# A change to a kernel

A Trainium2 kernel in raw Bass. Each change is traced through the code before it is run; then its result is given, and at the end why.

## The inputs

From the reference program:

~~~python
kernel_name = 'mk_conv_seq_d2_conv_nchw512_r2_c64233'
~~~

The reference program's inputs, by name, type and shape:

~~~text
x: float32 [8, 256, 48, 48]
L0_conv_Wk: float32 [256, 256]
L0_conv_bk: float32 [256]
L0_conv_Wq: float32 [256, 256]
L0_conv_bq: float32 [256]
L0_conv_Wv: float32 [256, 256]
L0_conv_bv: float32 [256]
L0_conv_Wp: float32 [256, 256]
L0_conv_bp: float32 [256]
L1_conv_w_qkv: float32 [768, 256]
L1_conv_w_dw: float32 [768, 1, 5, 5]
L1_conv_w_pw: float32 [96, 8, 8]
L1_conv_w_proj: float32 [256, 512]
L1_conv_bn_gamma: float32 [256]
L1_conv_bn_beta: float32 [256]
~~~

## The kernel

This version passes the check below. Parts that the changes do not touch are left out, as marked.

~~~python
from contextlib import ExitStack
import concourse.bass as bass
from concourse import mybir
from concourse.alu_op_type import AluOpType as ALU
ACT = mybir.ActivationFunctionType
F32 = mybir.dt.float32
F32R = mybir.dt.float32r
AX = mybir.AxisListType
P = 128
NIMG, C, H, W = 8, 256, 48, 48
HW = H * W
CT = C // P
CHUNK = 8 * W
NCH = HW // CHUNK
HEADS0, HD0 = 8, 32
PAIR = 2 * P
NPAIR = HW // PAIR
DIM, SCALE5, PAD = 8, 5, 2
HP, WP = H + 2 * PAD, W + 2 * PAD
NU = 6
PARTS = (1, 2, 1, 2, 0, 0)
HALVES = (0, 0, 1, 1, 0, 1)
EPS_ATT, EPS_BN = 1e-15, 1e-5
DY_PE = 3
NSH = 4
HALF = H // 2
RROWS = HALF + DY_PE - 1
DVE_TAPS = [(dy, dx) for dy in range(SCALE5) for dx in range(SCALE5) if not (dy < DY_PE and dx < NSH)]
NT = len(DVE_TAPS)
DG, AG = 10, HW // (2 * P)
DFIRST = PAD * WP - (DG * 2 * P - H * WP) // 2
assert DFIRST >= 0 and DFIRST + DG * 2 * P <= HP * WP and DFIRST + DG * 2 * P >= (PAD + H) * WP
PRODUCTS = ((0, 0, 0), (0, 1, 0), (2, 0, 1), (2, 1, 1))
SEG = (0, DG, DG + AG, 2 * DG + AG)
NTR = 2 * (DG + AG)
def slot_of(product):
    _, source, half = PRODUCTS[product]
    return 2 * source + half
def wait_count(eng, sem, value):
    if isinstance(value, int) and value <= 0:
        return
    eng.wait_ge(sem, value)
def settle(eng, value):
    return value if isinstance(value, int) else eng.snap(value)
def image_of(array, i):
    return array[i] if isinstance(i, int) else array[bass.ds(i, 1)].rearrange("o p c t -> p (o c) t")
def phase_l0(nc, dram, sem):
    with ExitStack() as ctx:
        def sb(name, shape, dtype=F32):
            return ctx.enter_context(nc.sbuf_tensor(name, shape, dtype))
        def ps(name, shape):
            return ctx.enter_context(nc.psum_tensor(name, shape, F32))
# ... lines 53 to 82 left out
        def ebank(n):
            return ep[:, n % 2, :].rearrange("p (t c) -> p t c", t=2)
# ... lines 85 to 92 left out
        NW = 6
        NE = 2 * NPAIR
        NK = CT * NCH
        PIECES = 4
        PIECE = HW // PIECES
        def piece(array, par, s):
            return array[:, par, :, s * PIECE:(s + 1) * PIECE]
        def split_input(eng, par, it):
            eng.wait_ge(x_in[1 - par], (it + 1 + par) * 16)
            return 1 - par
        block = ctx.enter_context(nc.Block())
        @block.sync
        def _(sp):
            for par in range(2):
                sp.dma_start(xs[:, par], dram["x"][par]).then_inc(x_in[par], 16)
                if par == 0:
                    for dst, name in ((wkqv, "wkqv"), (wp, "wp"), (bqv, "bqv"), (bkp, "bkp"),
                                      (ident, "ident"), (mask32, "mask32")):
                        sp.dma_start(dst[:], dram[name]).then_inc(w_in, 16)
            with sp.Fori(0, NIMG // 2 - 1) as it:
                for par in range(2):
                    written = sp.snap((2 * it + par + 1) * NPAIR)
                    stored = sp.snap((it + 1) * 16)
                    here = sp.snap(2 * it + par)
                    there = sp.snap(2 * it + par + 2)
                    sp.wait_ge(x1_done, written)
                    sp.dma_start(image_of(dram["x1"], here),
                                 xs[:, par]).then_inc(x_out[par], 16)
                    sp.wait_ge(x_out[par], stored)
                    sp.dma_start(xs[:, par], image_of(dram["x"], there)).then_inc(x_in[par], 16)
            for par in range(2):
                n = NIMG - 2 + par
                sp.wait_ge(x1_done, (n + 1) * NPAIR)
                sp.dma_start(dram["x1"][n], xs[:, par]).then_inc(x_out[par], 16)
            for par in range(2):
                sp.wait_ge(x_out[par], 16 * NIMG // 2)
# ... lines 129 to 133 left out
            def product3(out, left, right, start, stop):
                (lhi, llo), (rhi, rlo) = left, right
                nc.tensor.matmul(out, lhi, rhi, start=start, stop=False, skip_group_check=True)
                nc.tensor.matmul(out, lhi, rlo, start=False, stop=False, skip_group_check=True)
                return nc.tensor.matmul(out, llo, rhi, start=False, stop=stop, skip_group_check=True)
            def image(n, par):
                def x_part(kc, first, size):
                    return tuple(x[:, par, kc, first:first + size] for x in (xhi, xlo))
                def w_part(kc, first, size):
                    return tuple(w[:, kc, first:first + size] for w in (whi, wlo))
# ... lines 144 to 240 left out
        def _(act):
            act.wait_ge(w_in, 16 * NW)
            nc.scalar.copy(whi[:], wkqv[:]).then_inc(w_hi, 1)
            def high(par, s):
                nc.scalar.copy(piece(xhi, par, s), piece(xs, par, s)).then_inc(hi_ready, 1)
            act.wait_ge(x_in[0], 16)
            for s in range(PIECES):
                high(0, s)
            def image(n, par, it, nxt):
                def exponentials(g):
                    act.wait_ge(e_filled, n * NE + g + 1)
                    wait_count(act, ctx_step, n * NPAIR + g - 1)
                    nc.scalar.copy(ekT[:, g % 2], ebank(g)).then_inc(e_freed, 1)
                def exp_q(g):
                    act.wait_ge(q_shifted, n * NPAIR + g + 1)
                    nc.scalar.activation(qs[:, g], qs[:, g], ACT.Exp).then_inc(q_exp, 1)
                wait_count(act, e_filled, n * NE)
                for g in range(NK):
                    m, c = g // NCH, g % NCH
                    act.wait_ge(k_filled, n * NK + g + 1)
                    nc.scalar.activation(keys[:, m, c * CHUNK:(c + 1) * CHUNK], kx[:, (g + 1) % 2, :CHUNK],
                                         ACT.Identity, bias=bkp[:, 0, m:m + 1]).then_inc(k_freed, 1)
                wait_count(act, rk_ready, n)
                for m in range(CT):
                    act.wait_ge(nmax_ready, n * CT + m + 1)
                    nc.scalar.activation(keys[:, m, :], keys[:, m, :], ACT.Exp, bias=nmax[:, m:m + 1],
                                         accum_out=ksum[:, m:m + 1]).then_inc(exp_done, 1)
                for g in range(NPAIR):
                    if g >= 2:
                        exponentials(g - 2)
                    exp_q(g)
                    if nxt and 5 <= g < 5 + PIECES:
                        if g == 5:
                            wait_count(act, qv_filled, n * NPAIR)
                        high(split_input(act, par, it), g - 5)
                for g in range(NPAIR - 2, NPAIR):
                    exponentials(g)
                act.wait_ge(m_filled, n + 1)
                act.wait_ge(rk_ready, n + 1)
                wait_count(act, mtlo_ready, n)
                wait_count(act, x_filled, n * NPAIR)
                for h in range(CT):
                    last = nc.scalar.activation(mt[:, h], kx[:, 1, h * C:(h + 1) * C], ACT.Copy, scale=rk[:, h:h + 1])
                last.then_inc(mt_ready, 1)
                act.wait_ge(mt_ready, n + 1)
                nc.scalar.copy(mthi[:], mt[:]).then_inc(mthi_ready, 1)
                for g in range(NPAIR):
                    act.wait_ge(e_filled, n * NE + NPAIR + g + 1)
                    wait_count(act, x_filled, n * NPAIR + (g - 1 if g >= 2 else 0))
                    nc.scalar.copy(qnhi[:, g % 2], ebank(NPAIR + g)).then_inc(e_freed, 1)
            for par in range(2):
                image(par, par, 0, True)
            with act.Fori(1, NIMG // 2 - 1) as it:
                for par in range(2):
                    image(2 * it + par, par, it, True)
            for par in range(2):
                image(NIMG - 2 + par, par, NIMG // 2 - 1, par == 0)
        @block.gpsimd
        def _(pool):
            def image(n):
                for g in range(NPAIR):
                    pool.wait_ge(q_recip, n * NPAIR + g + 1)
                    qh = qs[:, g].rearrange("p t h d -> p (t h) d")
                    nc.gpsimd.tensor_tensor(qh, qh, qrc[:, g % 2].rearrange("p (h o) -> p h o", o=1).to_broadcast(
                        [P, 2 * HEADS0, HD0]), ALU.mult).then_inc(q_ready, 1)
            image(0)
            with pool.Fori(1, NIMG) as n:
                image(n)
        @block.vector
        def _(dve):
# ... lines 311 to 313 left out
            def low(n, par, s):
                dve.wait_ge(hi_ready, n * PIECES + s + 1)
                nc.vector.tensor_tensor(piece(xlo, par, s), piece(xs, par, s), piece(xhi, par, s).bitcast(F32),
                                        ALU.subtract).then_inc(lo_ready, 1)
            for s in range(PIECES):
                low(0, 0, s)
            def image(n, par, nxt):
                def values(g):
                    dve.wait_ge(qv_filled, n * NPAIR + g + 1)
# ... lines 323 to 345 left out
                def low_q(g):
                    dve.wait_ge(e_freed, n * NE + NPAIR + g + 1)
                    wait_count(dve, x_filled, n * NPAIR + (g - 1 if g >= 2 else 0))
                    nc.vector.tensor_tensor(qnlo[:, g % 2], ebank(NPAIR + g), qnhi[:, g % 2].bitcast(F32),
                                            ALU.subtract).then_inc(qnlo_ready, 1)
# ... lines 351 to 359 left out
                for m in range(CT):
                    dve.wait_ge(k_freed, n * NK + (m + 1) * NCH)
                    nc.vector.tensor_reduce(nmax[:, m:m + 1], keys[:, m, :], AX.X, ALU.max,
                                            negate=True).then_inc(nmax_ready, 1)
                for g in range(NPAIR):
                    values(g)
# ... lines 366 to 392 left out
def phase_l1(nc, dram, sem, bnst):
    with ExitStack() as ctx:
        def sb(name, shape, dtype=F32):
            return ctx.enter_context(nc.sbuf_tensor(name, shape, dtype))
        def ps(name, shape):
            return ctx.enter_context(nc.psum_tensor(name, shape, F32))
# ... lines 399 to 430 left out
        (w_in, x_in, zeroed, ones_set, w4_ready, pj_filled, pj_freed, rep_in0, rep_in1, tap_done,
         cv_filled, cv_freed, tr_filled, tr_freed, vk_step, vk_freed,
         vkm_ready, dsel_ready, sa_filled, sa_freed, sb_filled, sb_freed, den_filled, den_freed, r_ready,
         bc_filled, bc_freed, rhi_ready, rlo_ready, spread_ready, y_filled, y_freed, bn_done, y_out) = (
            sem(f"l1_{n}") for n in (
                "w_in x_in zeroed ones_set w4_ready pj_filled pj_freed rep_in0 rep_in1 tap_done "
                "cv_filled cv_freed tr_filled tr_freed vk_step vk_freed "
                "vkm_ready dsel_ready sa_filled sa_freed sb_filled sb_freed den_filled den_freed r_ready "
                "bc_filled bc_freed rhi_ready rlo_ready spread_ready y_filled y_freed bn_done y_out").split())
        rep_in = (rep_in0, rep_in1)
        NW = 10
        NDEN = NCH // 2
        BETWEEN = ((0, 1), (2, 3), (4,), (5,), (6,), (7,), (8, 9))
        def padded(b):
            return qpad[:, b, 0:HP * WP].rearrange("p (r c) -> p r c", r=HP)
        def bc_bank(j):
            return (pj if j < 2 else cv)[:, j % 2]
        def y_bank(k):
            return (tr if k % 4 < 2 else cv)[:, k % 2]
        def unit_at(i, u):
            return (i, u) if u < NU else (i + 1, u - NU)
        block = ctx.enter_context(nc.Block())
        @block.sync
        def _(sp):
            sp.dma_start(x1[:], dram["x1"][0]).then_inc(x_in, 16)
            for dst, name in ((wqkv, "wqkv"), (wproj, "wproj"), (pwbd, "pwbd"), (dws, "dws"), (pw4, "pw4"),
                              (dw4, "dw4"), (ident, "ident"), (mask8, "mask8"), (headsel, "headsel"),
                              (acc[:, 0, 0:8 * P].rearrange("p (c j h) -> p c j h", c=2, j=4), "spread")):
                sp.dma_start(dst if name == "spread" else dst[:], dram[name]).then_inc(w_in, 16)
            def image(i, nxt):
                for u in range(NU):
                    v_proj = settle(sp, i * (NU * NCH) + (u + 1) * NCH)
                    v_half = [settle(sp, (NU * i + u - 1) * NCH + 3 * (h + 1))
                              for h in range(2)]
                    if u == 3:
                        v_y = settle(sp, 2 * NCH * i)
                        at = settle(sp, i - 1)
                        if not isinstance(i, int) or i > 0:
                            sp.wait_ge(y_freed, v_y)
                            store_y(at)
                    if u == NU - 1 and nxt:
                        v_x = settle(sp, i * (NU * NCH) + NU * NCH)
                        at = settle(sp, i + 1)
                        sp.wait_ge(pj_filled, v_x)
                        sp.dma_start(x1[:], image_of(dram["x1"], at)).then_inc(x_in, 16)
                    sp.wait_ge(pj_freed, v_proj)
                    for h in range(2):
                        wait_count(sp, cv_filled, v_half[h])
                        for b in range(4):
                            for s in range(NSH):
                                first = h * HALF * WP + s
                                sp.dma_start(rep[32 * s:32 * s + 32, h, b, :],
                                             qpad[32 * b:32 * b + 32, u % 2, first:first + RROWS * WP]
                                             ).then_inc(rep_in[h], 16)
            def store_y(at):
                sp.dma_start(image_of(dram["y"], at), q[:, 0:2, :]).then_inc(y_out, 16)
            image(0, True)
            with sp.Fori(1, NIMG - 1) as i:
                image(i, True)
            image(NIMG - 1, False)
            sp.wait_ge(y_freed, 2 * NCH * NIMG)
            store_y(NIMG - 1)
            sp.wait_ge(y_out, 16 * NIMG)
        @block.tensor
        def _(pe):
            pe.wait_ge(w_in, 16 * NW)
            pe.wait_ge(w4_ready, 1)
            pe.wait_ge(spread_ready, 1)
            def project(i, u):
                if u == 0:
                    pe.wait_ge(x_in, 16 * i + 16)
                for c in range(NCH):
                    g = i * (NU * NCH) + u * NCH + c
                    wait_count(pe, pj_freed, g - 1)
                    if u == 2 and c == 0:
                        wait_count(pe, bc_freed, 4 * NCH * i)
                    for kc in range(CT):
                        mm = nc.tensor.matmul(pj[:, c % 2, :CHUNK], wqkv[:, kc, u, :],
                                              x1[:, kc, c * CHUNK:(c + 1) * CHUNK],
                                              start=(kc == 0), stop=(kc == CT - 1))
                    mm.then_inc(pj_filled, 1)
            def convolve(i, u):
                for c in range(NCH):
                    half, row = c // (NCH // 2), 8 * (c % (NCH // 2))
                    if c % (NCH // 2) == 0:
                        pe.wait_ge(rep_in[half], (i * NU + u + 1) * (16 * 16))
                    wait_count(pe, cv_freed, i * (NU * NCH) + u * NCH + c - 1)
                    if u == 0 and c == 0:
                        wait_count(pe, bc_freed, 4 * NCH * i)
                    if u == 1 and c == 0:
                        wait_count(pe, y_freed, 2 * NCH * i)
                    if c == 0:
                        pe.wait_ge(tap_done, (i * NU + u + 1) * NT)
                    for b in range(4):
                        taps = rep[:, half, b, :].rearrange("p (r c) -> p r c", c=WP)
                        for dy in range(DY_PE):
                            nc.tensor.matmul(cv[32 * b:32 * b + 32, c % 2, :CHUNK], w4[:, 4 * u + b, dy, :],
                                             taps[:, row + dy:row + dy + 8, 0:W],
                                             start=(dy == 0), stop=False, skip_group_check=True)
                    mm = nc.tensor.matmul(cv[:, c % 2, :CHUNK], pwbd[:, u, :], acc[:, u % 2, c * CHUNK:(c + 1) * CHUNK],
                                          start=False, stop=True, skip_group_check=True)
                    mm.then_inc(cv_filled, 1)
            def product(i, p, groups):
                u, source, half = PRODUCTS[p]
                last = (DG if source == 0 else AG) - 1
                base = i * NTR + SEG[p]
                def step(g):
                    pe.wait_ge(tr_freed, base + g + 1)
                    if g == 0:
                        wait_count(pe, vk_freed, i * 4 + p)
                        pe.wait_ge(ones_set, 1)
                    for t in range(2):
                        mm = nc.tensor.matmul(vk[:, 0:P + 1], kT[:, g % 2, t, :], vT[:, g % 2, t, :],
                                              start=(g == 0 and t == 0), stop=(g == last and t == 1))
                    mm.then_inc(vk_step, 1)
                for g in groups:
                    if g == 0 and source == 0:
                        pe.wait_ge(pj_freed, i * (NU * NCH) + (u + 2) * NCH)
                    if g == 0 and source == 1:
                        pe.wait_ge(cv_freed, i * (NU * NCH) + (u + 2) * NCH)
                    wait_count(pe, tr_freed, base + (g - 1 if g >= 2 else 0))
                    if g == 0 and p:
                        wait_count(pe, y_freed, 2 * NCH * i)
                    for t in range(2):
                        for kv in range(2):
                            if source == 0:
                                first = DFIRST + (2 * g + t) * P
                                src = qpad[:, kv, first:first + P]
                            else:
                                src = kva[:, kv, (2 * g + t) * P:(2 * g + t + 1) * P]
                            mm = nc.tensor.transpose(tr[:, g % 2, (2 * kv + t) * P:(2 * kv + t + 1) * P], src, ident[:])
                    mm.then_inc(tr_filled, 1)
                    if g >= 1:
                        step(g - 1)
                    if g == last:
                        step(g)
            def turn_product(i, p):
                pe.wait_ge(vkm_ready, 4 * i + p + 1)
                wait_count(pe, sb_freed, 4 * i + p)
                nc.tensor.transpose(ao[:, 0:P], vkm[:, p % 2, :], ident[:]).then_inc(sa_filled, 1)
            def project_product(i, p):
                pe.wait_ge(sa_freed, 4 * i + p + 1)
                nc.tensor.matmul(ao[:, P:P + C], vkmT[:, p % 2, :], wproj[:, slot_of(p), :],
                                 start=True, stop=True, skip_group_check=True).then_inc(sb_filled, 1)
            def denominators(i, d):
                if d == 0:
                    pe.wait_ge(sb_freed, 4 * i + 4)
                    pe.wait_ge(dsel_ready, 4 * i + 4)
                    pe.wait_ge(cv_freed, (i + 1) * NU * NCH)
                else:
                    pe.wait_ge(den_freed, i * NDEN + d)
                for j in range(4):
                    for e in range(2):
                        c = 2 * d + e
                        mm = nc.tensor.matmul(ao[32 * j:32 * j + 32, 0:CHUNK], dsel[:, j, e, :],
                                              q[:, j, c * CHUNK:(c + 1) * CHUNK], start=(e == 0), stop=(e == 1),
                                              skip_group_check=True)
                mm.then_inc(den_filled, 1)
            def attend(i, between):
                denominators(i, 0)
                if between:
                    product(i + 1, 0, BETWEEN[0])
                for c in range(NCH):
                    d = c // 2
                    if c % 2 == 0 and d + 1 < NDEN:
                        denominators(i, d + 1)
                    if c % 2 == 0:
                        pe.wait_ge(rhi_ready, i * NDEN + d + 1)
                        pe.wait_ge(rlo_ready, i * NDEN + d + 1)
                    for j in range(4):
                        if c >= 1:
                            pe.wait_ge(bc_freed, 4 * NCH * i + 4 * c + j - 3)
                        elif j == 0 and between:
                            pe.wait_ge(pj_freed, (i + 1) * (NU * NCH) + 2 * NCH)
                        nc.tensor.matmul(bc_bank(j)[:, :CHUNK], spread[:, c % 2, j, :], rhi[:, d % 2, :],
                                         start=True, stop=False)
                        nc.tensor.matmul(bc_bank(j)[:, :CHUNK], spread[:, c % 2, j, :], rlo[:, d % 2, :],
                                         start=False, stop=True).then_inc(bc_filled, 1)
                    if between:
                        product(i + 1, 0, BETWEEN[c + 1])
            def output(i, between):
                pe.wait_ge(bc_freed, 4 * NCH * (i + 1))
                if between:
                    pe.wait_ge(tr_freed, (i + 1) * NTR + DG)
                    pe.wait_ge(cv_freed, (i + 1) * (NU * NCH) + NCH)
                for c in range(NCH):
                    for m in range(CT):
                        k = 2 * c + m
                        if c >= 2:
                            pe.wait_ge(y_freed, 2 * NCH * i + k - 3)
                        for j in range(4):
                            mm = nc.tensor.matmul(y_bank(k)[:, :CHUNK], mt[:, j, m * P:(m + 1) * P],
                                                  q[:, j, c * CHUNK:(c + 1) * CHUNK], start=(j == 0), stop=(j == 3))
                        mm.then_inc(y_filled, 1)
            def image(i, prev, nxt):
                for u in range(NU):
                    if u == 0:
                        if prev:
                            attend(i - 1, True)
                        else:
                            product(i, 0, range(DG))
                    if u == 2:
                        product(i, 2, range(DG))
                    if u == 3:
                        turn_product(i, 2)
                    if u == 2:
                        turn_product(i, 1)
                    convolve(i, u)
                    if u + 2 < NU or nxt:
                        project(*unit_at(i, u + 2))
                    if u == 0 and prev:
                        output(i - 1, True)
                    if u == 0:
                        turn_product(i, 0)
                        project_product(i, 0)
                    if u == 1:
                        product(i, 1, range(AG))
                    if u == 2:
                        project_product(i, 1)
                    if u == 3:
                        project_product(i, 2)
                        product(i, 3, range(AG))
                    if u == 4:
                        turn_product(i, 3)
                    if u == 5:
                        project_product(i, 3)
            project(0, 0)
            project(0, 1)
            image(0, False, True)
            with pe.Fori(1, NIMG - 1) as i:
                image(i, True, True)
            image(NIMG - 1, True, False)
            attend(NIMG - 1, False)
            output(NIMG - 1, False)
        @block.scalar
        def _(act):
            act.wait_ge(w_in, 16 * NW)
            nc.scalar.copy(spread[:], acc[:, 0, 0:8 * P].rearrange("p (c j h) -> p c j h", c=2, j=4)
                           ).then_inc(spread_ready, 1)
            act.wait_ge(zeroed, 1)
            def project(i, u):
                if not (isinstance(i, int) and i == 0 and u < 2):
                    act.wait_ge(tap_done, (i * NU + u - 1) * NT)
                    for h in range(2):
                        act.wait_ge(rep_in[h], (i * NU + u - 1) * 256)
                    if u in (0, 1):
                        act.wait_ge(tr_filled, i * NTR)
                    if u in (2, 3):
                        act.wait_ge(tr_filled, i * NTR + DG)
                    if u in (4, 5):
                        act.wait_ge(tr_filled, i * NTR + SEG[3])
                        if not (isinstance(i, int) and i == 0):
                            act.wait_ge(y_filled, 2 * NCH * i)
                        wait_count(act, bn_done, 2 * NCH * i)
                        wait_count(act, y_out, 16 * i)
                for c in range(NCH):
                    act.wait_ge(pj_filled, i * (NU * NCH) + u * NCH + c + 1)
                    src = pj[:, c % 2, :CHUNK]
                    if PARTS[u] == 0:
                        nc.scalar.activation(q[:, HALVES[u], c * CHUNK:(c + 1) * CHUNK], src, ACT.Relu)
                    dst = padded(u % 2)[:, PAD + 8 * c:PAD + 8 * c + 8, PAD:PAD + W]
                    nc.scalar.copy(dst, src.rearrange("p (r c) -> p r c", c=W)).then_inc(pj_freed, 1)
            def convolve(i, u):
                if u < 4:
                    wait_count(act, tr_filled, i * NTR + (SEG[2] if u >= 2 else 0))
                elif not (isinstance(i, int) and i == 0):
                    act.wait_ge(y_filled, 2 * NCH * i)
                for c in range(NCH):
                    act.wait_ge(cv_filled, i * (NU * NCH) + u * NCH + c + 1)
                    span = slice(c * CHUNK, (c + 1) * CHUNK)
                    if PARTS[u] == 0:
                        dst = q[:, 2 + HALVES[u], span]
                    else:
                        dst = kva[:, PARTS[u] - 1, span]
                    nc.scalar.activation(dst, cv[:, c % 2, :CHUNK], ACT.Copy if PARTS[u] == 2 else ACT.Relu
                                         ).then_inc(cv_freed, 1)
            def product(i, p, groups):
                _, source, _ = PRODUCTS[p]
                last = (DG if source == 0 else AG) - 1
                base = i * NTR + SEG[p]
                for g in groups:
                    act.wait_ge(tr_filled, base + g + 1)
                    wait_count(act, vk_step, base + (g - 1 if g >= 2 else 0))
                    bank = tr[:, g % 2, :].rearrange("p (x t c) -> p x t c", x=2, t=2)
                    nc.scalar.activation(kT[:, g % 2], bank[:, 0], ACT.Relu)
                    nc.scalar.copy(vT[:, g % 2, :, 0:P], bank[:, 1]).then_inc(tr_freed, 1)
                    if g == last:
                        act.wait_ge(vk_step, base + last + 1)
                        wait_count(act, dsel_ready, 4 * i + p - 1)
                        nc.scalar.copy(vkraw[:, p % 2, :], vk[:, 0:P + 1]).then_inc(vk_freed, 1)
            def attend(i, between):
                for d in range(NDEN):
                    if between:
                        product(i + 1, 0, BETWEEN[0] if d == 0 else BETWEEN[2 * d - 1] + BETWEEN[2 * d])
                    act.wait_ge(r_ready, i * NDEN + d + 1)
                    wait_count(act, bc_filled, 4 * NCH * i + (8 if d == 2 else 0))
                    nc.scalar.copy(rhi[:, d % 2, :], rcp[:, d * CHUNK:(d + 1) * CHUNK]).then_inc(rhi_ready, 1)
                if between:
                    product(i + 1, 0, BETWEEN[2 * NDEN - 1] + BETWEEN[2 * NDEN])
            def turn_product(i, p):
                act.wait_ge(sa_filled, 4 * i + p + 1)
                nc.scalar.copy(vkmT[:, p % 2, :], ao[:, 0:P]).then_inc(sa_freed, 1)
            def project_product(i, p):
                act.wait_ge(sb_filled, 4 * i + p + 1)
                if not (isinstance(i, int) and i == 0):
                    act.wait_ge(y_filled, 2 * NCH * i)
                nc.scalar.copy(mt[:, slot_of(p), :], ao[:, P:P + C]).then_inc(sb_freed, 1)
            def output(i):
                for c in range(NCH):
                    for m in range(CT):
                        act.wait_ge(y_filled, 2 * NCH * i + 2 * c + 2)
                        nc.scalar.copy(q[:, m, c * CHUNK:(c + 1) * CHUNK], y_bank(2 * c + m)[:, :CHUNK]
                                       ).then_inc(y_freed, 1)
            def image(i, prev, nxt):
                for u in range(NU):
                    if u == 0:
                        if prev:
                            attend(i - 1, True)
                        else:
                            product(i, 0, range(DG))
                    if u == 2:
                        product(i, 2, range(DG))
                    if u == 3:
                        turn_product(i, 2)
                    if u == 2:
                        turn_product(i, 1)
                    convolve(i, u)
                    if u + 2 < NU or nxt:
                        project(*unit_at(i, u + 2))
                    if u == 0 and prev:
                        output(i - 1)
                    if u == 0:
                        turn_product(i, 0)
                        project_product(i, 0)
                    if u == 1:
                        product(i, 1, range(AG))
                    if u == 2:
                        project_product(i, 1)
                    if u == 3:
                        project_product(i, 2)
                        product(i, 3, range(AG))
                    if u == 4:
                        turn_product(i, 3)
                    if u == 5:
                        project_product(i, 3)
            project(0, 0)
            project(0, 1)
            image(0, False, True)
            with act.Fori(1, NIMG - 1) as i:
                image(i, True, True)
            image(NIMG - 1, True, False)
            attend(NIMG - 1, False)
            output(NIMG - 1)
        @block.gpsimd
        def _(pool):
            nc.gpsimd.memset(qpad[:], 0.0).then_inc(zeroed, 1)
            nc.gpsimd.memset(vT[:, :, :, P:P + 1], 1.0).then_inc(ones_set, 1)
            pool.wait_ge(w_in, 16 * NW)
            def image(i):
                for p in range(4):
                    pool.wait_ge(vk_freed, 4 * i + p + 1)
                    if p >= 2:
                        pool.wait_ge(sa_filled, 4 * i + p - 1)
                    else:
                        wait_count(pool, sa_filled, 4 * i)
                    nc.gpsimd.tensor_tensor(vkm[:, p % 2, :], vkraw[:, p % 2, 0:P], mask8[:], ALU.mult).then_inc(vkm_ready, 1)
                    wait_count(pool, den_filled, NDEN * i)
                    nc.gpsimd.tensor_tensor(dsel[:, slot_of(p)].rearrange("p e h -> p (e h)"),
                                            headsel[:].rearrange("p e h -> p (e h)"),
                                            vkraw[:, p % 2, P:P + 1].to_broadcast([P, 64]), ALU.mult
                                            ).then_inc(dsel_ready, 1)
            def attend(i):
                for d in range(NDEN):
                    pool.wait_ge(rhi_ready, i * NDEN + d + 1)
                    wait_count(pool, bc_filled, 4 * NCH * i + (8 if d == 2 else 0))
                    nc.gpsimd.tensor_tensor(rlo[:, d % 2, :], rcp[:, d * CHUNK:(d + 1) * CHUNK],
                                            rhi[:, d % 2, :].bitcast(F32), ALU.subtract).then_inc(rlo_ready, 1)
            image(0)
            with pool.Fori(1, NIMG) as i:
                attend(i - 1)
                image(i)
            attend(NIMG - 1)
        @block.vector
        def _(dve):
            dve.wait_ge(w_in, 16 * NW)
            dve.wait_ge(spread_ready, 1)
            nc.vector.tensor_tensor(w4[:], pw4[:].rearrange("p b (o c) -> p b o c", o=1).to_broadcast([P, NU * 4, DY_PE, 32]),
                                    dw4[:].rearrange("p b (r o) -> p b r o", o=1).to_broadcast([P, NU * 4, DY_PE, 32]),
                                    ALU.mult).then_inc(w4_ready, 1)
            def taps(i, u):
                dve.wait_ge(pj_freed, i * (NU * NCH) + (u + 1) * NCH)
                wait_count(dve, cv_filled, (i * NU + u - 1) * NCH)
                a = acc[:, u % 2].rearrange("p (r c) -> p r c", c=W)
                for k, (dy, dx) in enumerate(DVE_TAPS):
                    src = padded(u % 2)[:, dy:dy + H, dx:dx + W]
                    w = dws[:, u, SCALE5 * dy + dx:SCALE5 * dy + dx + 1]
                    if k == 0:
                        op = nc.vector.tensor_scalar(a, src, w, None, ALU.mult)
                    else:
                        dve.wait_ge(tap_done, (i * NU + u) * NT + k)
                        op = nc.vector.scalar_tensor_tensor(out=a, in0=src, scalar=w, in1=a, op0=ALU.mult, op1=ALU.add)
                    op.then_inc(tap_done, 1)
            def reciprocals(i, d):
                dve.wait_ge(den_filled, i * NDEN + d + 1)
                r = rcp[:, d * CHUNK:(d + 1) * CHUNK]
                nc.vector.tensor_scalar(r, ao[:, 0:CHUNK], EPS_ATT, None, ALU.add).then_inc(den_freed, 1)
                dve.wait_ge(den_freed, i * NDEN + d + 1)
                nc.vector.reciprocal(r, r).then_inc(r_ready, 1)
            def attend(i):
                reciprocals(i, 0)
                for c in range(NCH):
                    if c % 2 == 0 and c // 2 + 1 < NDEN:
                        reciprocals(i, c // 2 + 1)
                    for j in range(4):
                        k = 4 * c + j
                        dve.wait_ge(bc_filled, 4 * NCH * i + k + 1)
                        qc = q[:, j, c * CHUNK:(c + 1) * CHUNK]
                        nc.vector.tensor_tensor(qc, qc, bc_bank(j)[:, :CHUNK], ALU.mult).then_inc(bc_freed, 1)
            def statistics(i):
                for c in range(NCH):
                    for m in range(CT):
                        dve.wait_ge(y_freed, 2 * NCH * i + 2 * c + m + 1)
                        nc.vector.bn_stats(bnst_at(i, m, c), q[:, m, c * CHUNK:(c + 1) * CHUNK]).then_inc(bn_done, 1)
            def bnst_at(i, m, c):
                if isinstance(i, int):
                    return bnst[:, m, i, c, :]
                return bnst[:, m, bass.ds(i, 1), c, :].rearrange("p o s -> p (o s)")
            def image(i, prev):
                taps(i, 0)
                if prev:
                    attend(i - 1)
                taps(i, 1)
                taps(i, 2)
                if prev:
                    statistics(i - 1)
                for u in range(3, NU):
                    taps(i, u)
            image(0, False)
            with dve.Fori(1, NIMG) as i:
                image(i, True)
            attend(NIMG - 1)
            statistics(NIMG - 1)
def phase_out(nc, dram, sem, bnst):
    with ExitStack() as ctx:
        def sb(name, shape):
            return ctx.enter_context(nc.sbuf_tensor(name, shape, F32))
        RING = 4
# ... lines 878 to 893 left out
        def _(sp):
            sp.dma_start(gb[:], dram["gb"]).then_inc(g_in, 16)
            for n in range(NIMG):
                r = n % RING
                if n >= RING:
                    sp.wait_ge(store[r], 16 * (n // RING))
                sp.dma_start(yb[:, r], dram["y"][n]).then_inc(load[r], 16)
                sp.dma_start(xb[:, r], dram["x1"][n]).then_inc(load[r], 16)
        @block.gpsimd
        def _(pool):
            for n in range(NIMG):
                r = n % RING
                pool.wait_ge(summed, n + 1)
                pool.dma_start(dram["out"][n], yb[:, r]).then_inc(store[r], 16)
            for r in range(RING):
                pool.wait_ge(store[r], 16 * (NIMG // RING))
        @block.scalar
        def _(act):
            act.wait_ge(stat, CT + 1)
            nc.scalar.activation(rt[:], ve[:], ACT.Sqrt).then_inc(root, 1)
            act.wait_ge(stat, CT + 9)
            for n in range(NIMG):
                r = n % RING
                act.wait_ge(load[r], 32 * (n // RING + 1))
                for m in range(CT):
                    last = nc.scalar.activation(yb[:, r, m], yb[:, r, m], ACT.Identity, bias=sh[:, m:m + 1], scale=sc[:, m:m + 1])
                last.then_inc(scaled, 1)
        @block.vector
        def _(dve):
            done = [0]
            def step(op):
                done[0] += 1
                op.then_inc(stat, 1)
                dve.wait_ge(stat, done[0])
            for m in range(CT):
                step(nc.vector.bn_aggr(agg[:, m], bnst[:, m].rearrange("p i c s -> p (i c s)")))
            step(nc.vector.tensor_scalar(ve[:], agg[:, :, 1], EPS_BN, None, ALU.add))
            dve.wait_ge(root, 1)
            dve.wait_ge(g_in, 16)
            step(nc.vector.reciprocal(r0[:], rt[:]))
            step(nc.vector.tensor_tensor(t0[:], r0[:], r0[:], ALU.mult))
            step(nc.vector.tensor_tensor(t0[:], t0[:], ve[:], ALU.mult))
            step(nc.vector.tensor_scalar(t0[:], t0[:], -0.5, 1.5, ALU.mult, ALU.add))
            step(nc.vector.tensor_tensor(r0[:], r0[:], t0[:], ALU.mult))
            step(nc.vector.tensor_tensor(sc[:], r0[:], gb[:, 0], ALU.mult))
            step(nc.vector.tensor_tensor(t0[:], agg[:, :, 0], sc[:], ALU.mult))
            nc.vector.tensor_tensor(sh[:], gb[:, 1], t0[:], ALU.subtract).then_inc(stat, 1)
            for n in range(NIMG):
                r = n % RING
                dve.wait_ge(scaled, n + 1)
                nc.vector.tensor_tensor(yb[:, r], yb[:, r], xb[:, r], ALU.add).then_inc(summed, 1)
def build(nc, dram):
    with ExitStack() as ctx:
        def sem(name):
            return ctx.enter_context(nc.semaphore(name))
        bnst = ctx.enter_context(nc.sbuf_tensor("bnst", [P, CT, NIMG, NCH, 6], F32))
# ... lines 950 to 952 left out
def layouts(inputs):
    import numpy as np
    a = {n: np.ascontiguousarray(v) for n, v in inputs.items()}
    def columns(v, parts):
        return v.reshape(parts, P).T
# ... lines 958 to 975 left out
    out["pw4"] = np.tile(blocks.reshape(NU * 4, 32, 32).transpose(1, 0, 2), (NSH, 1, 1))
# ... lines 977 to 992 left out
def kernel(**inputs):
# ... lines 994 to 997 left out
    arrays, dram = {}, {}
    for name, a in layouts(inputs).items():
        arrays[f"in_{name}"] = a
        dram[name] = nc.dram_tensor(f"in_{name}", a.shape, mybir.dt.from_np(a.dtype), kind="ExternalInput").ap()
    for name in ("x1", "y"):
        dram[name] = nc.dram_tensor(f"scratch_{name}", (NIMG, P, CT, HW), F32).ap()
    dram["out"] = nc.dram_tensor("out_0", (NIMG, P, CT, HW), F32, kind="ExternalOutput").ap()
# ... lines 1005 to 1009 left out
~~~

## The check

Each version is built for the chip and then run in the instruction-level simulator with its race detector on. The run must end, and the outputs must be finite and agree with the reference within bounds. A version can fail by a data race, a semaphore race, a deadlock, NaN or inf, wrong values, a read of memory that it has not written, or a refusal by the build. The simulator fills memory that was never written with NaN and refuses most reads of bytes that still belong to an earlier tile.

## Change 1, to the kernel above

~~~diff
--- before.py
+++ after.py
@@ -440,7 +440,8 @@
         rep_in = (rep_in0, rep_in1)
         NW = 10
         NDEN = NCH // 2
-        BETWEEN = ((0, 1), (2, 3), (4,), (5,), (6,), (7,), (8, 9))
+        Y_CHUNKS = {1: (0, 1, 2), 2: (3, 4, 5)}
+        Y_STORED = 3
         def padded(b):
             return qpad[:, b, 0:HP * WP].rearrange("p (r c) -> p r c", r=HP)
         def bc_bank(j):
@@ -462,7 +463,7 @@
                     v_proj = settle(sp, i * (NU * NCH) + (u + 1) * NCH)
                     v_half = [settle(sp, (NU * i + u - 1) * NCH + 3 * (h + 1))
                               for h in range(2)]
-                    if u == 3:
+                    if u == Y_STORED:
                         v_y = settle(sp, 2 * NCH * i)
                         at = settle(sp, i - 1)
                         if not isinstance(i, int) or i > 0:
@@ -483,7 +484,7 @@
                                              qpad[32 * b:32 * b + 32, u % 2, first:first + RROWS * WP]
                                              ).then_inc(rep_in[h], 16)
             def store_y(at):
-                sp.dma_start(image_of(dram["y"], at), q[:, 0:2, :]).then_inc(y_out, 16)
+                sp.dma_start(image_of(dram["y"], at), q[:, 2:4, :]).then_inc(y_out, 16)
             image(0, True)
             with sp.Fori(1, NIMG - 1) as i:
                 image(i, True)
@@ -517,8 +518,8 @@
                     wait_count(pe, cv_freed, i * (NU * NCH) + u * NCH + c - 1)
                     if u == 0 and c == 0:
                         wait_count(pe, bc_freed, 4 * NCH * i)
-                    if u == 1 and c == 0:
-                        wait_count(pe, y_freed, 2 * NCH * i)
+                    if u in (2, 3) and c == 0:
+                        wait_count(pe, y_freed, 2 * NCH * i - (NCH if u == 2 else 0))
                     if c == 0:
                         pe.wait_ge(tap_done, (i * NU + u + 1) * NT)
                     for b in range(4):
@@ -550,7 +551,7 @@
                         pe.wait_ge(cv_freed, i * (NU * NCH) + (u + 2) * NCH)
                     wait_count(pe, tr_freed, base + (g - 1 if g >= 2 else 0))
                     if g == 0 and p:
-                        wait_count(pe, y_freed, 2 * NCH * i)
+                        wait_count(pe, y_freed, 2 * NCH * i - (NCH if p < 3 else 0))
                     for t in range(2):
                         for kv in range(2):
                             if source == 0:
@@ -587,13 +588,15 @@
                                               skip_group_check=True)
                 mm.then_inc(den_filled, 1)
             def attend(i, between):
+                def group(*gs):
+                    if between:
+                        product(i + 1, 0, gs)
                 denominators(i, 0)
-                if between:
-                    product(i + 1, 0, BETWEEN[0])
+                group(0, 1)
+                denominators(i, 1)
+                group(2, 3)
                 for c in range(NCH):
                     d = c // 2
-                    if c % 2 == 0 and d + 1 < NDEN:
-                        denominators(i, d + 1)
                     if c % 2 == 0:
                         pe.wait_ge(rhi_ready, i * NDEN + d + 1)
                         pe.wait_ge(rlo_ready, i * NDEN + d + 1)
@@ -606,17 +609,18 @@
                                          start=True, stop=False)
                         nc.tensor.matmul(bc_bank(j)[:, :CHUNK], spread[:, c % 2, j, :], rlo[:, d % 2, :],
                                          start=False, stop=True).then_inc(bc_filled, 1)
-                    if between:
-                        product(i + 1, 0, BETWEEN[c + 1])
-            def output(i, between):
+                    if c == 0:
+                        denominators(i, 2)
+                    group(c + 4)
+            def output(i, chunks, u):
                 pe.wait_ge(bc_freed, 4 * NCH * (i + 1))
-                if between:
-                    pe.wait_ge(tr_freed, (i + 1) * NTR + DG)
-                    pe.wait_ge(cv_freed, (i + 1) * (NU * NCH) + NCH)
-                for c in range(NCH):
+                if u is not None:
+                    pe.wait_ge(tr_freed, (i + 1) * NTR + (DG if u == 1 else SEG[3]))
+                    pe.wait_ge(cv_freed, (i + 1) * (NU * NCH) + (u + 1) * NCH)
+                for c in chunks:
                     for m in range(CT):
                         k = 2 * c + m
-                        if c >= 2:
+                        if c >= chunks[0] + 2:
                             pe.wait_ge(y_freed, 2 * NCH * i + k - 3)
                         for j in range(4):
                             mm = nc.tensor.matmul(y_bank(k)[:, :CHUNK], mt[:, j, m * P:(m + 1) * P],
@@ -624,35 +628,33 @@
                         mm.then_inc(y_filled, 1)
             def image(i, prev, nxt):
                 for u in range(NU):
-                    if u == 0:
-                        if prev:
-                            attend(i - 1, True)
-                        else:
-                            product(i, 0, range(DG))
+                    if u == 0 and prev:
+                        attend(i - 1, True)
+                    elif u == 0:
+                        product(i, 0, range(DG))
                     if u == 2:
                         product(i, 2, range(DG))
+                        turn_product(i, 1)
                     if u == 3:
                         turn_product(i, 2)
-                    if u == 2:
-                        turn_product(i, 1)
                     convolve(i, u)
+                    if u == 2 and prev:
+                        output(i - 1, Y_CHUNKS[u], u)
                     if u + 2 < NU or nxt:
                         project(*unit_at(i, u + 2))
-                    if u == 0 and prev:
-                        output(i - 1, True)
+                    if u == 1 and prev:
+                        output(i - 1, Y_CHUNKS[u], u)
                     if u == 0:
                         turn_product(i, 0)
                         project_product(i, 0)
                     if u == 1:
                         product(i, 1, range(AG))
-                    if u == 2:
-                        project_product(i, 1)
-                    if u == 3:
-                        project_product(i, 2)
+                    if u in (2, 3):
+                        project_product(i, u - 1)
+                    if u == 4:
                         product(i, 3, range(AG))
-                    if u == 4:
+                    if u == 5:
                         turn_product(i, 3)
-                    if u == 5:
                         project_product(i, 3)
             project(0, 0)
             project(0, 1)
@@ -661,7 +663,7 @@
                 image(i, True, True)
             image(NIMG - 1, True, False)
             attend(NIMG - 1, False)
-            output(NIMG - 1, False)
+            output(NIMG - 1, range(NCH), None)
         @block.scalar
         def _(act):
             act.wait_ge(w_in, 16 * NW)
@@ -679,10 +681,7 @@
                         act.wait_ge(tr_filled, i * NTR + DG)
                     if u in (4, 5):
                         act.wait_ge(tr_filled, i * NTR + SEG[3])
-                        if not (isinstance(i, int) and i == 0):
-                            act.wait_ge(y_filled, 2 * NCH * i)
-                        wait_count(act, bn_done, 2 * NCH * i)
-                        wait_count(act, y_out, 16 * i)
+                        wait_count(act, y_filled, 2 * NCH * i)
                 for c in range(NCH):
                     act.wait_ge(pj_filled, i * (NU * NCH) + u * NCH + c + 1)
                     src = pj[:, c % 2, :CHUNK]
@@ -693,8 +692,9 @@
             def convolve(i, u):
                 if u < 4:
                     wait_count(act, tr_filled, i * NTR + (SEG[2] if u >= 2 else 0))
-                elif not (isinstance(i, int) and i == 0):
-                    act.wait_ge(y_filled, 2 * NCH * i)
+                else:
+                    wait_count(act, bn_done, 2 * NCH * i)
+                    wait_count(act, y_out, 16 * i)
                 for c in range(NCH):
                     act.wait_ge(cv_filled, i * (NU * NCH) + u * NCH + c + 1)
                     span = slice(c * CHUNK, (c + 1) * CHUNK)
@@ -719,14 +719,15 @@
                         wait_count(act, dsel_ready, 4 * i + p - 1)
                         nc.scalar.copy(vkraw[:, p % 2, :], vk[:, 0:P + 1]).then_inc(vk_freed, 1)
             def attend(i, between):
+                groups = ((0, 1), (2, 3), (4, 5, 6))
                 for d in range(NDEN):
                     if between:
-                        product(i + 1, 0, BETWEEN[0] if d == 0 else BETWEEN[2 * d - 1] + BETWEEN[2 * d])
+                        product(i + 1, 0, groups[d])
                     act.wait_ge(r_ready, i * NDEN + d + 1)
                     wait_count(act, bc_filled, 4 * NCH * i + (8 if d == 2 else 0))
                     nc.scalar.copy(rhi[:, d % 2, :], rcp[:, d * CHUNK:(d + 1) * CHUNK]).then_inc(rhi_ready, 1)
                 if between:
-                    product(i + 1, 0, BETWEEN[2 * NDEN - 1] + BETWEEN[2 * NDEN])
+                    product(i + 1, 0, range(groups[-1][-1] + 1, DG))
             def turn_product(i, p):
                 act.wait_ge(sa_filled, 4 * i + p + 1)
                 nc.scalar.copy(vkmT[:, p % 2, :], ao[:, 0:P]).then_inc(sa_freed, 1)
@@ -735,43 +736,41 @@
                 if not (isinstance(i, int) and i == 0):
                     act.wait_ge(y_filled, 2 * NCH * i)
                 nc.scalar.copy(mt[:, slot_of(p), :], ao[:, P:P + C]).then_inc(sb_freed, 1)
-            def output(i):
-                for c in range(NCH):
+            def output(i, chunks):
+                for c in chunks:
                     for m in range(CT):
                         act.wait_ge(y_filled, 2 * NCH * i + 2 * c + 2)
-                        nc.scalar.copy(q[:, m, c * CHUNK:(c + 1) * CHUNK], y_bank(2 * c + m)[:, :CHUNK]
+                        nc.scalar.copy(q[:, 2 + m, c * CHUNK:(c + 1) * CHUNK], y_bank(2 * c + m)[:, :CHUNK]
                                        ).then_inc(y_freed, 1)
             def image(i, prev, nxt):
                 for u in range(NU):
-                    if u == 0:
-                        if prev:
-                            attend(i - 1, True)
-                        else:
-                            product(i, 0, range(DG))
+                    if u == 0 and prev:
+                        attend(i - 1, True)
+                    elif u == 0:
+                        product(i, 0, range(DG))
                     if u == 2:
                         product(i, 2, range(DG))
+                        turn_product(i, 1)
                     if u == 3:
                         turn_product(i, 2)
-                    if u == 2:
-                        turn_product(i, 1)
                     convolve(i, u)
+                    if u == 2 and prev:
+                        output(i - 1, Y_CHUNKS[u])
                     if u + 2 < NU or nxt:
                         project(*unit_at(i, u + 2))
-                    if u == 0 and prev:
-                        output(i - 1)
+                    if u == 1 and prev:
+                        output(i - 1, Y_CHUNKS[u])
                     if u == 0:
                         turn_product(i, 0)
                         project_product(i, 0)
                     if u == 1:
                         product(i, 1, range(AG))
-                    if u == 2:
-                        project_product(i, 1)
-                    if u == 3:
-                        project_product(i, 2)
+                    if u in (2, 3):
+                        project_product(i, u - 1)
+                    if u == 4:
                         product(i, 3, range(AG))
-                    if u == 4:
+                    if u == 5:
                         turn_product(i, 3)
-                    if u == 5:
                         project_product(i, 3)
             project(0, 0)
             project(0, 1)
@@ -780,7 +779,7 @@
                 image(i, True, True)
             image(NIMG - 1, True, False)
             attend(NIMG - 1, False)
-            output(NIMG - 1)
+            output(NIMG - 1, range(NCH))
         @block.gpsimd
         def _(pool):
             nc.gpsimd.memset(qpad[:], 0.0).then_inc(zeroed, 1)
@@ -850,7 +849,7 @@
                 for c in range(NCH):
                     for m in range(CT):
                         dve.wait_ge(y_freed, 2 * NCH * i + 2 * c + m + 1)
-                        nc.vector.bn_stats(bnst_at(i, m, c), q[:, m, c * CHUNK:(c + 1) * CHUNK]).then_inc(bn_done, 1)
+                        nc.vector.bn_stats(bnst_at(i, m, c), q[:, 2 + m, c * CHUNK:(c + 1) * CHUNK]).then_inc(bn_done, 1)
             def bnst_at(i, m, c):
                 if isinstance(i, int):
                     return bnst[:, m, i, c, :]
@@ -859,12 +858,10 @@
                 taps(i, 0)
                 if prev:
                     attend(i - 1)
-                taps(i, 1)
-                taps(i, 2)
-                if prev:
-                    statistics(i - 1)
-                for u in range(3, NU):
+                for u in range(1, NU):
                     taps(i, u)
+                    if u == 3 and prev:
+                        statistics(i - 1)
             image(0, False)
             with dve.Fori(1, NIMG) as i:
                 image(i, True)
~~~

### Trace

1. The diff in order, without judgement.
 - `BETWEEN` is replaced by `Y_CHUNKS = {1: (0, 1, 2), 2: (3, 4, 5)}` and `Y_STORED = 3`.
 - SP: the y store stays at u = 3 but its source becomes `q[:, 2:4, :]`.
 - PE `convolve`: the `y_freed` wait moves from u = 1 to u = 2 (12i - 6) and u = 3 (12i). PE `product`: the `y_freed` wait becomes 12i - 6 for p < 3.
 - PE `attend`: `denominators(i, 1)` goes before the loop, `denominators(i, 2)` after c = 0; product groups are redistributed.
 - PE `output` takes chunks and a unit; with a unit it waits on `tr_freed` and `cv_freed`.
 - PE `image`: output moves to u = 1 (after project) and u = 2 (after convolve); `product(i, 3)` moves from u = 3 to u = 4; `turn_product(i, 3)` moves to u = 5.
 - ACT `project`: waits on `bn_done` and `y_out` leave; ACT `convolve` gains them for u >= 4. ACT `attend`, `output` and `image` follow PE.
 - DVE: `bn_stats` reads `q[:, 2 + m]`, and `statistics` runs after `taps(i, 3)`.

2. Constants: NU = 6, NCH = 6, NT = 25 - 12 = 13, DG = 10, AG = 2304 // 256 = 9, SEG = (0, 10, 19, 29), NTR = 38. `tr_filled` rises by one per group of transposes: 10, 9, 10, 9 for products 0 to 3.

3. `attend` groups. PE emits 0, 1, then 2, 3, then `group(c + 4)` for c = 0..5, which is 4..9: ten groups. ACT takes (0, 1), (2, 3), (4, 5, 6), then `range(7, 10)`, in the same order. Before ACT copies `rhi` for d = 2 it handles group 6, which PE issues after c = 2. PE at c = 2 waits `rhi_ready` for d = 1, which ACT has already produced after groups 2, 3. ACT's d = 2 copy waits `bc_filled` 24i + 8, met after c = 1. PE needs the third `rhi` only at c = 4. This order advances.

4. `denominators(i, 1)` waits `den_freed` 3i + 1, which DVE gives in `reciprocals(i, 0)`. `denominators(i, 2)` waits 3i + 2. DVE calls `reciprocals(i, 1)` at c = 0, before its multiplies, so this arrives. DVE calls `reciprocals(i, 2)` at c = 2, after the c = 1 multiplies; its input was filled after PE's c = 0, so it does not hold PE up.

5. Next, the move of `product(i, 3)`. Does any wait rely on its transposes having been issued by u = 3? ACT `project` keeps `if u in (0, 1): act.wait_ge(tr_filled, i * NTR)`; that line is outside the hunks. At u = 4 of image 0, `unit_at(0, 6)` is (1, 0), so ACT runs `project(1, 0)` and waits for `tr_filled >= 38`.

6. `tr_filled` at that point on PE. Image 0, u = 0: `product(0, 0, range(DG))` gives 10. End of u = 1: `product(0, 1)` gives 19. Start of u = 2: `product(0, 2)` gives 29. u = 3 now issues `turn_product(0, 2)`, `convolve(0, 3)`, `project(0, 5)` and `project_product(0, 2)`: no transposes into `tr`. u = 4 issues `convolve(0, 4)`, then `project(1, 0)`, and only then `product(0, 3, range(AG))`. The count stands at 29 while PE is in `project(1, 0)`.

7. Can PE pass `project(1, 0)` without ACT? Its chunks have g = 36..41 and `wait_count(pe, pj_freed, g - 1)`. ACT has finished the six units of image 0, so `pj_freed` is 36. c = 0 asks 35 and passes; c = 1 asks 36 and passes; c = 2 asks 37. The 37th increment is ACT's first copy in `project(1, 0)`, which comes after its wait for 38. PE waits on ACT's copy, and ACT waits on transposes that stand behind PE's wait. Each engine's stream runs its waits in program order, so neither can step around.

8. Could another engine raise either count? `tr_filled` is incremented only by PE's `product`, and `pj_freed` only by ACT's `project`. SP, GpSimd and DVE raise neither. In the version before, `product(i, 3)` was issued at the end of u = 3, so 38 was reached before u = 4. The cycle is new.

9. Does execution reach this point? ACT `project(0, 4)` and `project(0, 5)` wait for `tr_filled` 29, already met. The `y_filled`, `bn_done` and `y_out` counts are 0 for i = 0, and `wait_count` drops them. `convolve(0, 4)` on PE needs `tap_done` 65, which DVE's `taps(0, 4)` gives; `pj_freed` 30 for it came from `project(0, 4)`. The x1 reload waits for `pj_filled` 36 at SP u = 5. SP at u = 5 of image 0 needs `pj_freed` 36 only after the reload, so `x_in` reaches 32 for PE `project(1, 0)`. ACT's other waits in `project(1, 0)`, `tap_done` 65 and `rep_in` 1280 per half, are met by unit 4. Only 38 is missing.

10. A second look, at the delayed output. ACT `project_product(i, 0)` still has `act.wait_ge(y_filled, 2 * NCH * i)` and still runs at u = 0. For i = 1 it needs 12, while PE's `output(0, ...)` now comes at u = 1 and u = 2 behind `convolve(1, 1)`. There, c = 2 asks `cv_freed` 36 + 6 + 1 = 43, but ACT has freed 42 and is held. That is a second certain cycle, in image 1, behind the first.

11. Could a race show up before the stop? In image 0 the y store, statistics and output do not run (`at` guarded, `prev` false). `kva` for product 3 is written by `convolve(0, 2)` and `convolve(0, 3)` and not rewritten before image 1. The moved `q` halves 2:4 are written by ACT `convolve(0, 4)` with no earlier reader. The order of turn 1, turn 2 and their projections is as before, with the same `sa_freed` and `sb_freed` waits. The printed lines give no conflict there.

12. Left-out lines hold the phase-1 tensor declarations and part of phase 0; the cycle in steps 5 to 8 needs only printed waits. The change of `q` halves would matter from image 1 on, which is never completed. Forecast: the run stops in phase 1, image 0, u = 4, with ACT at `tr_filled >= 38` (29 reached) and PE at `pj_freed >= 37` (36 reached), on every schedule.

Verdict before the run: it deadlocks (chance of passing: 2 in 100).

### Result

The version deadlocked.

~~~text
DeadlockException: Deadlock detected!
simulate(): machine quiescent with 37 timeline(s) still parked — deadlock:
  Core 0: ACT waits for PE, PE waits for ACT.
  The program has branches, so an instruction said to be still to come may never run.
  Core 0: ACT is stuck at I-9329 (EventSemaphore, just before kernel.py:691): l1_tr_filled (Sem146) is 29 and must be >= 38. PE I-6141 (Matmult, kernel.py:562) would add 1, but comes 12 instructions after I-6125, where PE is stuck; 84 more instructions would add to it.
  Core 0: PE is stuck at I-6125 
~~~

## Trying a fix

Steps 5 to 7 found it: ACT wants `l1_tr_filled` 38, has 29; the cut message leaves PE's count unseen. Only product 2's `qpad` reads matter, so ask 9 fewer. Step 10's `y_filled` cycle needs `project_product(i, 0)` after both outputs, hence turn 1 behind it.

~~~diff
--- before.py
+++ after.py
@@ -635,5 +635,4 @@
                     if u == 2:
                         product(i, 2, range(DG))
-                        turn_product(i, 1)
                     if u == 3:
                         turn_product(i, 2)
@@ -647,7 +646,9 @@
                     if u == 0:
                         turn_product(i, 0)
-                        project_product(i, 0)
                     if u == 1:
                         product(i, 1, range(AG))
+                    if u == 2:
+                        project_product(i, 0)
+                        turn_product(i, 1)
                     if u in (2, 3):
                         project_product(i, u - 1)
@@ -677,5 +678,5 @@
                         act.wait_ge(rep_in[h], (i * NU + u - 1) * 256)
                     if u in (0, 1):
-                        act.wait_ge(tr_filled, i * NTR)
+                        act.wait_ge(tr_filled, i * NTR - AG)
                     if u in (2, 3):
                         act.wait_ge(tr_filled, i * NTR + DG)
@@ -751,5 +752,4 @@
                     if u == 2:
                         product(i, 2, range(DG))
-                        turn_product(i, 1)
                     if u == 3:
                         turn_product(i, 2)
@@ -763,7 +763,9 @@
                     if u == 0:
                         turn_product(i, 0)
-                        project_product(i, 0)
                     if u == 1:
                         product(i, 1, range(AG))
+                    if u == 2:
+                        project_product(i, 0)
+                        turn_product(i, 1)
                     if u in (2, 3):
                         project_product(i, u - 1)
~~~

ACT `project(1, 0)` now asks `tr_filled` 29, which product 2 has supplied; `kva` keeps its full count in ACT `convolve`. `mt` is rewritten only after all twelve y products of the previous image. Turn 1 follows `sb_freed` 4i + 1, and GpSimd's p = 3 mask gets `sa_filled` 4i + 2 before product 3 needs it. The new risk is the later use of `ao` and `vkmT`, but both keep their handshakes. A hidden fault in left-out lines remains possible. Chance of passing: 87 in 100.

The patched version passed the check.

The pass confirms the set of hunks; none was run alone, and it was not run on a chip. It cures the fault: `kva` keeps its full wait in ACT `convolve`. Given up: turn 1 before `convolve(i, 2)`, and product 0's projection in u = 0. "before product 3 needs it" is false: `pool.wait_ge(vk_freed, 4 * i + p + 1)` puts the p = 3 mask after product 3, and the mask needs that count.

## Why change 1 failed

The rule comes from the code: each engine runs its own stream in order, so a wait may not count increments that stand behind another engine's wait for something that this engine does only after its own wait. Before the change, `product(i, 3, range(AG))` at u = 3 came ahead of `project(i + 1, 0)`, so the full count was reachable. The taps and `rep` loads, which also read `qpad`, have their own waits on `tap_done` and `rep_in`.

A chip would be harmed too (not run): the waits cannot be met, and the Trainium skill's page "Debugging Trainium Hangs" lists unsatisfiable semaphore waits as a cause of hangs.

The trace in hindsight. The forecast was right. One detail of step 11 does not hold: `convolve(0, 4)` writes only `q[:, 2]`, since `HALVES[4]` is 0, and `q[:, 3]` is written by `convolve(0, 5)`, which is not reached. Nothing rested on it. Steps 5 to 7 decide the case and hold. The result confirms the count on the ACT side and the cycle of ACT and PE; the PE count of step 7 is not in the printed text and rests on the recount. The second cycle of step 10 holds by recount: 36 + 6 + 2 - 1 = 43 against 42 freed, with ACT held at `y_filled` 12. The run stopped before it, so no run showed it. The patched version lacks it, because `project_product(i, 0)` now follows the output call of u = 2. Nothing decisive rested on left-out lines.

To carry over. When a block that raises a running semaphore count is moved later in one engine's loop, recount every wait on that semaphore whose constant includes that block's increments, including those in unedited lines and for the next image's units, and check that the increments do not stand behind a wait for something that the held engine does only later in its own stream.
